# A change to a kernel

A Trainium2 kernel in Tile. Each change is traced through the code before it is run; then its result is given, and at the end why.

## The reference

~~~python
import numpy as np
import jax
import jax.numpy as jnp
def _softmax(x, axis=-1):
    return jax.nn.softmax(x, axis=axis)
def _gelu(x):
    return jax.nn.gelu(x, approximate=True)
def _silu(x):
    return jax.nn.silu(x)
def _sigmoid(x):
    return jax.nn.sigmoid(x)
def _layernorm(x, axis=-1, eps=1e-5):
    m = jnp.mean(x, axis=axis, keepdims=True)
    v = jnp.var(x, axis=axis, keepdims=True)
    return (x - m) / jnp.sqrt(v + eps)
def _scatter_add(tgt, idx, src, axis=0):
    return tgt.at[idx].add(src)
def _segment_sum(src, seg, n):
    return jax.ops.segment_sum(src, seg, n)
kernel_name = 'mk_adj_preln_d2_adj_512_1e29cc'
def setup_inputs(seed: int = 0):
    np.random.seed(seed)
    _w = jnp.asarray
    def _rec_inputs():
        import jax
        import jax.numpy as jnp
        _gk = jax.random.key(seed)
        x = -1.394e-06 + 0.9999 * jax.random.normal(jax.random.fold_in(_gk, 1), (64, 256, 512), jnp.float32)
        _a = jax.random.bernoulli(jax.random.fold_in(_gk, 2), 0.03125, (64, 256, 256))
        adj = _a.astype(jnp.int32)
        return x, adj
    x, adj = _rec_inputs()
    def _L0_gnn_setup():
        import jax, jax.numpy as jnp
        import numpy as np
        NEG_INF = -1000000000.0
        NEG_SLOPE = 0.2
        def gat_layer(x, mask, W, a_src, a_dst, bias, concat):
            B, N, _ = x.shape
            H, F = a_src.shape
            xl = (x @ W).reshape(B, N, H, F)
            asrc = jnp.einsum('bnhf,hf->bnh', xl, a_src)
            adst = jnp.einsum('bnhf,hf->bnh', xl, a_dst)
            e = jax.nn.leaky_relu(asrc[:, :, None, :] + adst[:, None, :, :], NEG_SLOPE)
            e = jnp.where(mask[..., None], e, NEG_INF)
            attn = jax.nn.softmax(e, axis=1)
            out = jnp.einsum('bsdh,bshf->bdhf', attn, xl)
            if concat:
                out = out.reshape(B, N, H * F)
            else:
                out = out.mean(axis=2)
            return out + bias
        key = jax.random.key(seed)
        ks = jax.random.split(key, 10)
        B, N, Din, Fh, H, Dout = (8, 1024, 512, 256, 4, 512)
        s = 0.05
        return {'adj': jax.random.randint(ks[0], (B, N, N), 0, 2, dtype=jnp.int32), 'x': jax.random.normal(ks[1], (B, N, Din), dtype=jnp.float32), 'W1': jax.random.normal(ks[2], (Din, H * Fh), dtype=jnp.float32) * s, 'att_src1': jax.random.normal(ks[3], (H, Fh), dtype=jnp.float32) * s, 'att_dst1': jax.random.normal(ks[4], (H, Fh), dtype=jnp.float32) * s, 'b1': jax.random.normal(ks[5], (H * Fh,), dtype=jnp.float32) * s, 'W2': jax.random.normal(ks[6], (H * Fh, Dout), dtype=jnp.float32) * s, 'att_src2': jax.random.normal(ks[7], (1, Dout), dtype=jnp.float32) * s, 'att_dst2': jax.random.normal(ks[8], (1, Dout), dtype=jnp.float32) * s, 'b2': jax.random.normal(ks[9], (Dout,), dtype=jnp.float32) * s}
    _L0_gnn_all = _L0_gnn_setup()
    _L0_gnn_in = {k: v for k, v in _L0_gnn_all.items() if k in ('W1', 'att_src1', 'att_dst1', 'b1', 'W2', 'att_src2', 'att_dst2', 'b2', )}
    del _L0_gnn_all
    def _L1_gnn_setup():
        import jax, jax.numpy as jnp
        import numpy as np
        NEG_INF = -1e+30
        NEG_SLOPE = 0.2
        key = jax.random.key(seed)
        k1, k2, k3, k4, k5 = jax.random.split(key, 5)
        B, N, D, H = (2, 2048, 512, 8)
        k = D // H
        return {'x': jax.random.normal(k1, (B, N, D), dtype=jnp.float32), 'A': jax.random.randint(k2, (B, N, N), 0, 2, dtype=jnp.int32), 'W_proj': jax.random.normal(k3, (D, D), dtype=jnp.float32) * (1.0 / np.sqrt(D)), 'W_att': jax.random.normal(k4, (H, 2 * k), dtype=jnp.float32) * (1.0 / np.sqrt(2 * k)), 'b_att': jax.random.normal(k5, (H,), dtype=jnp.float32) * 0.01}
    _L1_gnn_all = _L1_gnn_setup()
    _L1_gnn_in = {k: v for k, v in _L1_gnn_all.items() if k in ('W_proj', 'W_att', 'b_att', )}
    del _L1_gnn_all
    return {
        "x": x,
        "adj": adj,
        "L0_gnn_W1": _L0_gnn_in["W1"],
        "L0_gnn_att_src1": _L0_gnn_in["att_src1"],
        "L0_gnn_att_dst1": _L0_gnn_in["att_dst1"],
        "L0_gnn_b1": _L0_gnn_in["b1"],
        "L0_gnn_W2": _L0_gnn_in["W2"],
        "L0_gnn_att_src2": _L0_gnn_in["att_src2"],
        "L0_gnn_att_dst2": _L0_gnn_in["att_dst2"],
        "L0_gnn_b2": _L0_gnn_in["b2"],
        "L1_gnn_W_proj": _L1_gnn_in["W_proj"],
        "L1_gnn_W_att": _L1_gnn_in["W_att"],
        "L1_gnn_b_att": _L1_gnn_in["b_att"],
    }
def reference(x, adj, L0_gnn_W1, L0_gnn_att_src1, L0_gnn_att_dst1, L0_gnn_b1, L0_gnn_W2, L0_gnn_att_src2, L0_gnn_att_dst2, L0_gnn_b2, L1_gnn_W_proj, L1_gnn_W_att, L1_gnn_b_att):
    import jax
    import jax.numpy as jnp
    def _L0_gnn_ref(adj, x, W1, att_src1, att_dst1, b1, W2, att_src2, att_dst2, b2):
        import jax, jax.numpy as jnp
        import numpy as np
        NEG_INF = -1000000000.0
        NEG_SLOPE = 0.2
        def gat_layer(x, mask, W, a_src, a_dst, bias, concat):
            B, N, _ = x.shape
            H, F = a_src.shape
            xl = (x @ W).reshape(B, N, H, F)
            asrc = jnp.einsum('bnhf,hf->bnh', xl, a_src)
            adst = jnp.einsum('bnhf,hf->bnh', xl, a_dst)
            e = jax.nn.leaky_relu(asrc[:, :, None, :] + adst[:, None, :, :], NEG_SLOPE)
            e = jnp.where(mask[..., None], e, NEG_INF)
            attn = jax.nn.softmax(e, axis=1)
            out = jnp.einsum('bsdh,bshf->bdhf', attn, xl)
            if concat:
                out = out.reshape(B, N, H * F)
            else:
                out = out.mean(axis=2)
            return out + bias
        B, N, _ = adj.shape
        mask = (adj > 0) | jnp.eye(N, dtype=bool)[None]
        h = jax.nn.elu(gat_layer(x, mask, W1, att_src1, att_dst1, b1, concat=True))
        h = gat_layer(h, mask, W2, att_src2, att_dst2, b2, concat=False)
        return h
    def _L1_gnn_ref(x, A, W_proj, W_att, b_att):
        import jax, jax.numpy as jnp
        import numpy as np
        NEG_INF = -1e+30
        NEG_SLOPE = 0.2
        B, N, _ = x.shape
        H, two_k = W_att.shape
        k = two_k // 2
        xp = jnp.einsum('bnd,do->bno', x, W_proj)
        xh = xp.reshape(B, N, H, k).transpose(0, 2, 1, 3)
        a_src = jnp.einsum('bhnk,hk->bhn', xh, W_att[:, :k])
        a_dst = jnp.einsum('bhnk,hk->bhn', xh, W_att[:, k:])
        scores = a_src[:, :, :, None] + a_dst[:, :, None, :] + b_att[None, :, None, None]
        scores = jax.nn.leaky_relu(scores, negative_slope=NEG_SLOPE)
        mask = (A > 0)[:, None, :, :]
        scores = jnp.where(mask, scores, NEG_INF)
        att = jax.nn.softmax(scores, axis=-1)
        out = jax.nn.relu(jnp.einsum('bhij,bhjk->bhik', att, xh))
        return out.transpose(0, 2, 1, 3).reshape(B, N, H * k)
    h = jnp.maximum(_layernorm(x, axis=-1), 0.0)
    x = x + _L0_gnn_ref(adj, h, L0_gnn_W1, L0_gnn_att_src1, L0_gnn_att_dst1, L0_gnn_b1, L0_gnn_W2, L0_gnn_att_src2, L0_gnn_att_dst2, L0_gnn_b2)
    h = jnp.maximum(_layernorm(x, axis=-1), 0.0)
    x = x + _L1_gnn_ref(h, adj, L1_gnn_W_proj, L1_gnn_W_att, L1_gnn_b_att)
    return x
~~~

## The kernel

This version passes the check below.

~~~python
from contextlib import ExitStack
import concourse.bass as bass
import concourse.tile as tile
from concourse import mybir
from concourse.masks import make_identity
from concourse._compat import with_exitstack
F32 = mybir.dt.float32
BF16 = mybir.dt.bfloat16
I32 = mybir.dt.int32
AF = mybir.ActivationFunctionType
ALU = mybir.AluOpType
AX = mybir.AxisListType
PSUM = bass.MemoryType.PSUM
DRAM = bass.MemoryType.DRAM
P = 128
SLOPE = 0.2
EPS = 1e-5
NEG = -(2.0 ** 100)
FAR = 2.0 ** 57
OPEN = 2.0 ** 120
EVEN = 2.0 ** -80
def rows_of(ap: bass.AP, n: int) -> bass.AP:
    return bass.AP(tensor=ap.tensor, offset=ap.offset, ap=[[0, P], [1, n]])
class Product:
    def __init__(self, nc, ps_sum, ps_mm, work, lhs, rhs, put):
        self.nc, self.ps_sum, self.ps_mm, self.work, self.lhs, self.rhs, self.put = (
            nc, ps_sum, ps_mm, work, lhs, rhs, put)
        self.nk, self.n = rhs.shape[2], rhs.shape[3]
    def product(self, to, i, first, last):
        for c in range(self.nk):
            self.nc.tensor.matmul(to[:, :self.n], self.lhs[:, i, c, :], self.rhs[:, i, c, :],
                                  start=(first and c == 0), stop=(last and c == self.nk - 1),
                                  skip_group_check=True)
    def kept(self, name):
        s = self.work.tile([P, 268], F32, name=name)
        self.nc.scalar.activation(s[:, :self.n], self.sum[:, :self.n], AF.Copy)
        return s
    def p1(self):
        self.sum = self.ps_sum.tile([P, 512], F32, name="sum")
        self.product(self.sum, 0, True, False)
        self.s1 = self.kept("s1")
    def p2(self):
        pm = self.ps_mm.tile([P, 512], F32, name="pm")
        self.product(pm, 1, True, True)
        self.put(0, 0, pm, self.s1)
    def p5(self):
        self.pm = self.ps_mm.tile([P, 512], F32, name="pm")
        self.product(self.pm, 3, True, False)
    def p6(self):
        self.product(self.sum, 2, False, False)
        self.u2 = self.kept("u2")
    def p7(self):
        self.product(self.sum, 4, False, False)
        self.u3 = self.kept("u3")
    def c22(self):
        self.put(1, 1, self.pm, self.u3)
    def p4(self):
        self.product(self.sum, 5, False, True)
        self.put(1, 0, self.sum, None)
    def p3(self):
        self.product(self.pm, 6, False, True)
        self.put(0, 1, self.pm, self.u2)
@with_exitstack
def short_path(ctx, tc, flags, x, adj, w1, att_src1, att_dst1, b1, w2, att_src2, att_dst2, b2, w_proj, w_att,
               b_att, out):
    nc = tc.nc
    B, N, D = x.shape
    H1, F1 = att_src1.shape
    HF = H1 * F1
    D2 = w2.shape[1]
    H3 = w_att.shape[0]
    K3 = w_att.shape[1] // 2
    T = N // P
    DC = D // P
    HC = HF // P
    G = 4
    Q = 256
    assert N == 2 * P and D == D2 == H3 * K3 == 2 * Q and H1 == G and H3 == 2 * G and F1 == Q and T == 2
    const = ctx.enter_context(tc.tile_pool(name="const", bufs=1))
    io = ctx.enter_context(tc.tile_pool(name="io", bufs=2))
    work = ctx.enter_context(tc.tile_pool(name="work", bufs=2))
    small = ctx.enter_context(tc.tile_pool(name="small", bufs=4))
    dram = ctx.enter_context(tc.tile_pool(name="dram", bufs=4, space=DRAM))
    ps_sum = ctx.enter_context(tc.tile_pool(name="ps_sum", bufs=2, space=PSUM))
    ps_mm = ctx.enter_context(tc.tile_pool(name="ps_mm", bufs=4, space=PSUM))
    ps_tr = ctx.enter_context(tc.tile_pool(name="ps_tr", bufs=2, space=PSUM))
    ctx.enter_context(tc.manual_schedule())
    ident = const.tile([P, P], F32, name="ident")
    make_identity(nc, ident)
    eye = const.tile([P, T, N], BF16, name="eye")
    nc.vector.memset(eye, 0.0)
    for t in range(T):
        nc.vector.tensor_copy(eye[:, t, t * P:(t + 1) * P], ident)
    ones = const.tile([P, 1], F32, name="ones")
    nc.vector.memset(ones, 1.0)
    neg_half = const.tile([P, T], F32, name="neg_half")
    nc.vector.memset(neg_half, -0.5)
    ends = const.tile([P, 2, B], F32, name="ends")
    L1, L2, L3 = 4, 1, 2 * G
    w1_sb = [const.tile([P, 7, DC // 2, L1 + Q], F32, name="w1a_sb"),
             const.tile([P, 7, DC // 2, Q], F32, name="w1b_sb")]
    w2_sb = const.tile([P, 7, HC // 2, L2 + Q], F32, name="w2_sb")
    wp_sb = const.tile([P, 7, DC // 2, L3 + Q], F32, name="wp_sb")
    b1_sb = const.tile([P, HF], F32, name="b1_sb")
    b2_sb = const.tile([P, D2], F32, name="b2_sb")
    batt_sb = const.tile([P, H3], F32, name="batt_sb")
    xl1 = const.tile([P, T, H1, L1 + Q + 1], F32, name="xl1")
    xl2 = const.tile([P, T, 2, L2 + Q + 1], F32, name="xl2")
    xl3 = const.tile([P, T, H3, K3 + 1], F32, name="xl3")
    lg3 = const.tile([P, T, 2, L3], F32, name="lg3")
    nc.gpsimd.memset(xl1[:, :, :, L1 + Q:], 1.0)
    nc.gpsimd.memset(xl2[:, :, :, L2 + Q:], 1.0)
    nc.gpsimd.memset(xl3[:, :, :, K3:], 1.0)
    class Norm:
        def __init__(self):
            self.stats = small.tile([P, T, 6], F32, name="stats")
            self.mv = small.tile([P, T, 2], F32, name="mv")
        def part(self, src, t):
            nc.vector.bn_stats(self.stats[:, t, :], src[:, t, :])
            nc.vector.bn_aggr(self.mv[:, t, :], self.stats[:, t, :])
        def end(self):
            ve = small.tile([P, 2, T], F32, name="ve")
            nc.vector.tensor_scalar(ve[:, 0, :], self.mv[:, :, 1], EPS, None, ALU.add)
            nc.vector.tensor_scalar(ve[:, 1, :], self.mv[:, :, 0], -1.0, None, ALU.mult)
            rstd = small.tile([P, T], F32, name="rstd")
            nc.gpsimd.tensor_tensor(rstd, ve[:, 0, :], neg_half, ALU.pow)
            off = small.tile([P, T], F32, name="off")
            nc.gpsimd.tensor_tensor(off, ve[:, 1, :], rstd, ALU.mult)
            return rstd, off
    def norm(src, rstd, off):
        h = work.tile([P, T, D], F32, name="h", bufs=1)
        for t in range(T):
            nc.scalar.activation(h[:, t, :], src[:, t, :], AF.Relu, bias=off[:, t:t + 1],
                                 scale=rstd[:, t:t + 1])
        return h
    def turn(h, c, pt):
        for k in range(2):
            for t in range(T):
                nc.tensor.transpose(pt[:, k, t * P:(t + 1) * P], h(t, c + k), ident)
    def away(h):
        kept = dram.tile([T, 4, P, P], F32, name="kept_h")
        nc.sync.dma_start(kept.rearrange("t a p e -> p t a e"), h.rearrange("p t (a e) -> p t a e", a=4))
        nc.sync.dma_start(h, kept.rearrange("t a (j q) e -> (a j) t (q e)", q=4))
    def back(h, a):
        for t in range(T):
            nc.vector.transpose(a[:, 4 * t:4 * t + 2].rearrange("p r k (j q) -> p q (r k) j", q=4),
                                h[:, t].rearrange("p (q c i) -> p q c i", q=4, c=4))
    def left(a, nk):
        a11, a12, s2, s1, s3, a22, s4 = (a[:, i] for i in range(7))
        nc.gpsimd.tensor_tensor(s1, s3, a22, ALU.add)
        nc.gpsimd.tensor_tensor(s2, s1, a11, ALU.subtract)
        nc.gpsimd.tensor_tensor(s3, s3, a11, ALU.subtract)
        nc.gpsimd.tensor_tensor(s4, a12, s2, ALU.subtract)
    def left_of(h, gone):
        a = work.tile([P, 7, DC // 2, P], F32, name="hs")
        if gone:
            back(h, a)
        else:
            for r in range(2):
                pt = ps_tr.tile([P, 2, N], F32, name="pt")
                turn(lambda t, c: h[:, t, c * P:(c + 1) * P], 2 * r, pt)
                nc.scalar.activation(a[:, r:r + 5:4], pt.rearrange("p k (t q) -> p t k q", t=T), AF.Copy)
        left(a, DC // 2)
        return a
    def spread(w, heads):
        kept = dram.tile([heads, P, T], F32, name=f"kept{heads}")
        nc.sync.dma_start(kept.rearrange("h p t -> p h t"), w)
        rows = []
        for h in range(0, heads, 2):
            k = min(2, heads)
            bc = work.tile([P, k, P, T], F32, name=f"bc{k}", bufs=3 * k - 2)
            nc.sync.dma_start(bc.rearrange("p h q t -> p (h q t)"), rows_of(kept[h:h + k], k * N))
            rows += [bc[:, i].rearrange("p q t -> p t q") for i in range(k)]
        return rows
    def total(dst, pm, add):
        if add is None:
            nc.scalar.activation(dst, pm, AF.Copy)
        else:
            nc.vector.tensor_tensor(dst, pm, add, ALU.add)
    def put1(i):
        at, n = (0, L1 + Q) if i == 0 else (L1, Q)
        def put(t, half, pm, add):
            total(xl1[:, t, 2 * i + half, at:at + n], pm[:, :n], add if add is None else add[:, :n])
        return put
    def put2(t, half, pm, add):
        n = L2 + Q
        total(xl2[:, t, half, :n], pm[:, :n], add if add is None else add[:, :n])
    def put3(t, half, pm, add):
        def heads(s):
            return s[:, L3:L3 + Q].rearrange("p (h k) -> p h k", h=G)
        total(lg3[:, t, half, :], pm[:, :L3], add if add is None else add[:, :L3])
        total(xl3[:, t, half * G:(half + 1) * G, :K3], heads(pm), add if add is None else heads(add))
    def exps(ex, n, a, o):
        for i, of, by in ((2, o, SLOPE - 1.0), (0, a, 1.0), (1, a, SLOPE)):
            nc.scalar.activation(ex(slice(i * n, (i + 1) * n)), of, AF.Exp, scale=by)
    def weigh(dst, bc, xw, yw, mask, op):
        wy = work.tile([P, T, P], F32, name="wy", bufs=3)
        nc.scalar.activation(wy, bc, AF.Copy, scale=yw)
        nc.vector.scalar_tensor_tensor(dst, wy.rearrange("p t q -> p (t q)"), xw, mask, ALU.max, op)
    class Graph:
        def __init__(self, b):
            self.b = b
        def load(self):
            self.xs = io.tile([P, T, D], F32, name="xs")
            nc.sync.dma_start(self.xs, x[self.b].rearrange("(t p) d -> p t d", p=P))
            self.ad = io.tile([P, T, N], I32, name="ad")
            nc.sync.dma_start(self.ad, adj[self.b].rearrange("(t p) n -> p t n", p=P))
        def masks(self):
            self.mask = work.tile([P, T, N], BF16, name="mask")
            nc.vector.scalar_tensor_tensor(self.mask, self.ad, 0.0, eye, ALU.is_gt, ALU.max)
            a01 = self.a01 = work.tile([P, T, N], BF16, name="a01", bufs=1)
            nc.vector.tensor_scalar(a01, self.ad, 0.0, None, ALU.is_gt)
            deg = small.tile([P, T], F32, name="deg")
            nc.vector.tensor_reduce(deg, a01, AX.X, ALU.add)
            none = small.tile([P, T], F32, name="none")
            nc.vector.tensor_scalar(none, deg, 0.5, EVEN, ALU.is_lt, ALU.mult)
            for t in range(T):
                nc.vector.tensor_scalar(a01[:, t, :], a01[:, t, :], OPEN, none[:, t:t + 1], ALU.mult, ALU.add)
        def stats1(self):
            n = Norm()
            for t in range(T):
                n.part(self.xs, t)
            self.ro = n.end()
            exs = self.exs = small.tile([P, 6 * (H1 + 1 + H3)], F32, name="exs")
            self.ex1 = exs[:, :6 * H1].rearrange("p (i t) -> p i t", t=T)
            self.ex2 = exs[:, 6 * H1:6 * (H1 + 1)].rearrange("p (i t) -> p i t", t=T)
            self.ex3 = exs[:, 6 * (H1 + 1):].rearrange("p (i h t) -> p i h t", i=3, t=T)
        def norm1(self):
            self.h = norm(self.xs, *self.ro)
        def bias(self):
            nc.gpsimd.tensor_tensor(self.xs, self.xs, b2_sb[:, None, :].to_broadcast([P, T, D]), ALU.add)
        def away1(self):
            away(self.h)
        def turn1(self):
            a = left_of(self.h, True)
            self.m1 = [Product(nc, ps_sum, ps_mm, work, a, w1_sb[i], put1(i)) for i in range(2)]
            self.e = {}
        def cap3(self):
            self.cap = work.tile([P, T, N], BF16, name="cap")
            for s in range(T):
                nc.sync.dma_start_transpose(self.cap[:, :, s * P:(s + 1) * P], self.a01[:, s, :])
        def exp1(self):
            exps(lambda sl: self.ex1[:, sl].rearrange("p h t -> p t h"), H1, xl1[:, :, 0, :L1], xl1[:, :, 1, :L1])
            self.bc1 = spread(self.ex1[:, 2 * H1:], H1)
            self.zt = [work.tile([P, HF], F32, name=f"z{t}", bufs=1) for t in range(T)]
        def edges1(self, h):
            e = self.e[1, h] = work.tile([P, T, N], F32, name="e", bufs=8)
            for s in range(T):
                weigh(e[:, s, :], self.bc1[h], self.ex1[:, h, s:s + 1], self.ex1[:, H1 + h, s:s + 1],
                      self.mask[:, s, :], ALU.mult)
        def gat1(self, g, t):
            self.pms = []
            for h in (2 * g, 2 * g + 1):
                pm = ps_mm.tile([P, 512], F32, name="pm")
                for s in range(T):
                    nc.tensor.matmul(pm[:, :Q + 1], self.e[1, h][:, s, t * P:(t + 1) * P], xl1[:, s, h, L1:],
                                     start=(s == 0), stop=(s == T - 1))
                self.pms.append((h, pm))
        def out1(self, g, t):
            z = self.zt[t]
            for h, pm in self.pms:
                r = small.tile([P, 1], F32, name="r1")
                nc.vector.reciprocal(r, pm[:, Q:Q + 1])
                sl = slice(h * F1, (h + 1) * F1)
                nc.vector.scalar_tensor_tensor(z[:, sl], pm[:, :Q], r, b1_sb[:, sl], ALU.mult, ALU.add)
            ez = work.tile([P, 2 * F1], F32, name="ez")
            nc.scalar.activation(ez, z[:, 2 * g * F1:2 * (g + 1) * F1], AF.Relu, scale=-1.0)
            nc.scalar.activation(ez, ez, AF.Exp, scale=-1.0)
            self.e["ez", g, t] = ez
        def elu1(self, g, t):
            z = self.zt[t][:, 2 * g * F1:2 * (g + 1) * F1]
            nc.vector.scalar_tensor_tensor(z, self.e["ez", g, t], -1.0, z, ALU.add, ALU.max)
        def turn2(self, r, k):
            if r == 0 and k == 0:
                self.a2 = work.tile([P, 7, HC // 2, P], F32, name="h1s", bufs=1)
                self.m2 = Product(nc, ps_sum, ps_mm, work, self.a2, w2_sb, put2)
            pt = ps_tr.tile([P, 2, N], F32, name="pt")
            turn(lambda t, c: self.zt[t][:, c * P:(c + 1) * P], 4 * r + 2 * k, pt)
            nc.scalar.activation(self.a2[:, r:r + 5:4, 2 * k:2 * k + 2], pt.rearrange("p k (t q) -> p t k q", t=T),
                                 AF.Copy)
            if r == 1 and k == 1:
                left(self.a2, HC // 2)
        def exp2(self):
            exps(lambda sl: self.ex2[:, sl].rearrange("p h t -> p t h"), 1, xl2[:, :, 0, :L2], xl2[:, :, 1, :L2])
            self.bc2 = spread(self.ex2[:, 2:3], 1)
        def edges2(self):
            e = self.e[2] = work.tile([P, T, N], F32, name="e", bufs=8)
            for s in range(T):
                weigh(e[:, s, :], self.bc2[0], self.ex2[:, 0, s:s + 1], self.ex2[:, 1, s:s + 1],
                      self.mask[:, s, :], ALU.mult)
        def gat2(self, t):
            if t == 0:
                self.x2 = work.tile([P, T, D], F32, name="x2")
            self.pms = []
            for half in range(2):
                pm = ps_mm.tile([P, 512], F32, name="pm")
                n = Q + 1 - half
                for s in range(T):
                    nc.tensor.matmul(pm[:, :n], self.e[2][:, s, t * P:(t + 1) * P], xl2[:, s, half, L2:L2 + n],
                                     start=(s == 0), stop=(s == T - 1))
                self.pms.append(pm)
        def out2(self, t):
            r = small.tile([P, 1], F32, name="r2")
            nc.vector.reciprocal(r, self.pms[0][:, Q:Q + 1])
            for half in range(2):
                sl = slice(half * Q, (half + 1) * Q)
                nc.vector.scalar_tensor_tensor(self.x2[:, t, sl], self.pms[half][:, :Q], r, self.xs[:, t, sl],
                                               ALU.mult, ALU.add)
        def stats3(self, t):
            if t == 0:
                self.n3 = Norm()
            self.n3.part(self.x2, t)
            if t == T - 1:
                self.ro = self.n3.end()
        def norm3(self):
            self.h = norm(self.x2, *self.ro)
        def turn3(self):
            self.m3 = Product(nc, ps_sum, ps_mm, work, left_of(self.h, False), wp_sb, put3)
        def exp3(self):
            nc.vector.tensor_tensor(lg3[:, :, :, :G], lg3[:, :, :, :G],
                                    batt_sb.rearrange("p (a h) -> p a h", a=2)[:, None].to_broadcast([P, T, 2, G]),
                                    ALU.add)
            for i, at, by in ((2, G, SLOPE - 1.0), (0, 0, 1.0), (1, 0, SLOPE)):
                nc.scalar.activation(self.ex3[:, i].rearrange("p (a h) t -> p t a h", a=2), lg3[:, :, :, at:at + G],
                                     AF.Exp, scale=by)
            self.bc3 = spread(self.ex3[:, 2], H3)
        def edges3(self, h):
            e = self.e[3, h] = work.tile([P, T, N], F32, name="e", bufs=8)
            for s in range(T):
                weigh(e[:, s, :], self.bc3[h], self.ex3[:, 0, h, s:s + 1], self.ex3[:, 1, h, s:s + 1],
                      self.cap[:, s, :], ALU.min)
        def gat3(self, a, t):
            pm = self.pm = ps_mm.tile([P, 512], F32, name="pm")
            pv = pm[:, :G * (K3 + 1)].rearrange("p (h k) -> p h k", h=G)
            for h in range(G):
                for s in range(T):
                    nc.tensor.matmul(pv[:, h, :], self.e[3, a * G + h][:, s, t * P:(t + 1) * P],
                                     xl3[:, s, a * G + h, :], start=(s == 0), stop=(s == T - 1))
        def out3(self, a, t):
            pv = self.pm[:, :G * (K3 + 1)].rearrange("p (h k) -> p h k", h=G)
            r = small.tile([P, G, 1], F32, name="r3")
            nc.vector.reciprocal(r, pv[:, :, K3:])
            o = work.tile([P, G, K3], F32, name="o", bufs=4)
            nc.vector.scalar_tensor_tensor(o, pv[:, :, :K3], 0.0, r.to_broadcast([P, G, K3]), ALU.max, ALU.mult)
            to = self.x2[:, t, a * Q:(a + 1) * Q]
            nc.gpsimd.tensor_tensor(to, to, o.rearrange("p h k -> p (h k)"), ALU.add)
        def range(self):
            nc.vector.tensor_reduce(ends[:, 0, self.b:self.b + 1], self.exs, AX.X, ALU.max)
            nc.vector.tensor_reduce(ends[:, 1, self.b:self.b + 1], self.exs, AX.X, ALU.min)
        def store(self):
            nc.sync.dma_start(out[self.b].rearrange("(t p) d -> p t d", p=P), self.x2)
    graphs = [Graph(b) for b in range(B)]
    def blocks(w):
        return ((w[:, 0], w[:, 3]), (w[:, 1], w[:, 6]))
    def bring(w, src, at, r, by, squares=False):
        nk, n = w.shape[2], w.shape[3]
        for half in range(2):
            dst = blocks(w)[r][half][:, :, n - Q:]
            cols = src[:, at + half * Q:at + (half + 1) * Q]
            if squares:
                for a in range(4):
                    by[half].dma_start(dst[32 * a:32 * (a + 1)], cols[a * P:(a + 1) * P].rearrange(
                        "(c i) f -> i c f", c=4)[:, r * nk:(r + 1) * nk])
            else:
                by[half].dma_start(dst, cols.rearrange("(c p) f -> p c f", p=P)[:, r * nk:(r + 1) * nk])
    def right(w):
        b11, b21, t2, t1, t3, t4, b22 = (w[:, i] for i in range(7))
        for dst, p, m in ((t3, t1, b22), (t1, t1, b11), (t2, b22, t1), (t4, b21, t2)):
            nc.vector.tensor_tensor(dst, p, m, ALU.subtract)
            yield
    def dot(dst, u, v):
        prod = work.tile([P, Q], F32, name="wy", bufs=3)
        nc.vector.tensor_tensor_reduce(prod, u, v, 1.0, 0.0, ALU.mult, ALU.add, dst)
    att1 = [work.tile([P, H1, F1], F32, name="x2") for i in range(2)]
    att2 = [work.tile([P, D2], F32, name="e", bufs=8) for i in range(2)]
    va2 = small.tile([P, HC, 2, 2], F32, name="va2", bufs=1)
    graphs[0].load()
    nc.scalar.dma_start(att1[0].rearrange("p h f -> p (h f)"), rows_of(att_src1, HF))
    for r in range(2):
        for i in range(2):
            bring(w1_sb[i], w1, 2 * Q * i, r, (nc.sync, nc.scalar), squares=True)
        if r == 0:
            nc.scalar.dma_start(att1[1].rearrange("p h f -> p (h f)"), rows_of(att_dst1, HF))
    graphs[0].stats1()
    graphs[0].norm1()
    graphs[0].away1()
    nc.sync.dma_start(b2_sb, rows_of(b2, D2))
    for a, src in zip(att2, (att_src2, att_dst2)):
        nc.sync.dma_start(a, rows_of(src, D2))
    bring(w2_sb, w2, 0, 0, (nc.sync, nc.sync))
    nc.sync.dma_start(b1_sb, rows_of(b1, HF))
    bring(w2_sb, w2, 0, 1, (nc.sync, nc.sync))
    nc.sync.dma_start(batt_sb, rows_of(b_att, H3))
    for r in range(2):
        bring(wp_sb, w_proj, 0, r, (nc.sync, nc.sync))
    for r in range(2):
        for s in range(2):
            for h in range(H1):
                for c in range(2):
                    dot(blocks(w1_sb[0])[r][s][:, c, h:h + 1], blocks(w1_sb[h // 2])[r][h % 2][:, c, -Q:], att1[s][:, h, :])
            if r == 1 and s == 0:
                graphs[0].turn1()
    for _ in right(w1_sb[0]):
        pass
    def weights_for_0():
        yield from right(w1_sb[1])
        graphs[0].masks()
        graphs[0].bias()
        for r in range(2):
            for c in range(4):
                for s in range(2):
                    for half in range(2):
                        dot(va2[:, 4 * r + c, s, half:half + 1], blocks(w2_sb)[r][half][:, c, -Q:],
                            att2[s][:, half * Q:(half + 1) * Q])
                    yield
        for r in range(2):
            for s in range(2):
                v = va2[:, 4 * r:4 * r + 4, s]
                nc.vector.tensor_tensor(blocks(w2_sb)[r][s][:, :, 0:1], v[:, :, 0:1], v[:, :, 1:2], ALU.add)
            yield
        yield from right(w2_sb)
    def weights_for_1():
        att3 = work.tile([P, H3, 2 * K3], F32, name="x2")
        nc.sync.dma_start(att3.rearrange("p h f -> p (h f)"), rows_of(w_att, H3 * 2 * K3))
        yield
        for c in range(DC):
            for s in range(2):
                for half in range(2):
                    blk = blocks(wp_sb)[c // 2][half][:, c % 2, -Q:].rearrange("p (h k) -> p h k", h=G)
                    prod = work.tile([P, G, K3], F32, name="o", bufs=4)
                    nc.gpsimd.tensor_tensor(prod, blk, att3[:, half * G:(half + 1) * G, s * K3:(s + 1) * K3],
                                            ALU.mult)
                    nc.vector.tensor_reduce(blocks(wp_sb)[c // 2][half][:, c % 2, (1 - s) * G:(2 - s) * G], prod, AX.X,
                                            ALU.add)
                yield
        yield from right(wp_sb)
    order = """
        -1 exp2, -2 edges3 0, 0 m1a p2, 0 m1a p5, -2 edges3 1, 0 m1a p6, -2 edges3 2, 0 m1b p1,
        -2 edges3 3, 0 m1a p7, 0 m1a c22, -2 edges3 4, 0 m1b p2, 0 m1a p4, 0 m1a p3, 0 exp1, -2 edges3 5,
        -2 gat3 0 0, -2 out3 0 0, 0 m1b p6, -1 edges2, -2 edges3 6, 0 m1b p5, -2 gat3 0 1, -2 out3 0 1, -2 edges3 7,
        0 m1b p7, 0 m1b c22, -1 gat2 0, -1 out2 0, -1 stats3 0, 0 edges1 0, 0 m1b p4, 0 m1b p3,
        -1 gat2 1, 0 edges1 1, -1 out2 1, 0 edges1 2, 0 edges1 3, 1 load, 0 gat1 0 0, 0 out1 0 0, -2 gat3 1 0,
        -2 out3 1 0, 0 cap3, -1 stats3 1, 0 gat1 0 1, -1 norm3, 0 out1 0 1, -2 gat3 1 1, 0 elu1 0 0, -2 out3 1 1, -2 store,
        0 gat1 1 0, 0 out1 1 0, -1 turn3, 0 elu1 0 1, 0 gat1 1 1, 0 out1 1 1, 0 elu1 1 0, 0 elu1 1 1,
        -1 m3 p1, 1 stats1, -1 m3 p2, 0 turn2 0 0, 0 turn2 0 1, -1 m3 p5, -1 m3 p6, 0 turn2 1 0, 0 turn2 1 1,
        1 norm1, 1 away1, 0 m2 p1, -1 m3 p7, -1 m3 c22, 1 masks, 0 m2 p2, -1 m3 p4, -1 m3 p3, -1 exp3,
        -2 range, 0 m2 p6, 0 m2 p5, 1 turn1, 0 m2 p7, 0 m2 c22, 1 m1a p1, 0 m2 p4, 1 bias, 0 m2 p3
    """
    graphs[0].m1[0].p1()
    order = [item.split() for item in order.split(",")]
    later = {0: (weights_for_0(), "turn2"), 1: (weights_for_1(), "turn3")}
    for r in range(B + 2):
        pieces, by = later.get(r, (iter(()), ""))
        for off, what, *args in order:
            b = r + int(off)
            if not 0 <= b < B:
                continue
            if what == by:
                for _ in pieces:
                    pass
            of = graphs[b]
            if what in ("m1a", "m1b"):
                of = of.m1["ab".index(what[2])]
                what = args.pop(0)
            elif what in ("m2", "m3"):
                of = getattr(of, what)
                what = args.pop(0)
            getattr(of, what)(*map(int, args))
            next(pieces, None)
    top = small.tile([P, 4], F32, name="top")
    nc.vector.tensor_reduce(top[:, 0:1], ends[:, 0, :], AX.X, ALU.max)
    nc.vector.tensor_reduce(top[:, 1:2], ends[:, 1, :], AX.X, ALU.min)
    nc.vector.tensor_scalar(top[:, 2:3], top[:, 0:1], FAR, None, ALU.is_gt)
    nc.vector.tensor_scalar(top[:, 3:4], top[:, 1:2], 1.0 / FAR, None, ALU.is_lt)
    pf = ps_tr.tile([P, 2, N], F32, name="pt")
    nc.tensor.matmul(pf[:2, 0, 0:1], top[:, 2:4], ones, start=True, stop=True)
    pair = small.tile([2, 1], F32, name="pair")
    nc.vector.tensor_copy(pair, pf[:2, 0, 0:1])
    pf = ps_tr.tile([P, 2, N], F32, name="pt")
    nc.tensor.matmul(pf[:1, 0, 0:1], pair, ones[:2, :], start=True, stop=True)
    nc.vector.tensor_scalar(flags, pf[:1, 0, 0:1], 0.5, float(B), ALU.is_gt, ALU.mult)
@with_exitstack
def general_path(ctx, tc, count, x, adj, w1, att_src1, att_dst1, b1, w2, att_src2, att_dst2, b2, w_proj, w_att,
                 b_att, out):
    nc = tc.nc
    B, N, D = x.shape
    H1, F1 = att_src1.shape
    HF = H1 * F1
    D2 = w2.shape[1]
    H3 = w_att.shape[0]
    K3 = w_att.shape[1] // 2
    T = N // P
    DC = D // P
    HC = HF // P
    FC = F1 // P
    G = 4
    const = ctx.enter_context(tc.tile_pool(name="g_const", bufs=1))
    work = ctx.enter_context(tc.tile_pool(name="g_work", bufs=1))
    small = ctx.enter_context(tc.tile_pool(name="g_small", bufs=2))
    ps_mm = ctx.enter_context(tc.tile_pool(name="g_ps_mm", bufs=3, space=PSUM))
    ps_tr = ctx.enter_context(tc.tile_pool(name="g_ps_tr", bufs=2, space=PSUM))
    ps_bc = ctx.enter_context(tc.tile_pool(name="g_ps_bc", bufs=1, space=PSUM))
    ps_co = ctx.enter_context(tc.tile_pool(name="g_ps_co", bufs=1, space=PSUM))
    def norm_relu_t(src):
        stats = small.tile([P, T, 6], F32, name="stats")
        mv = small.tile([P, T, 2], F32, name="mv")
        for t in range(T):
            nc.vector.bn_stats(stats[:, t, :], src[:, t, :])
            nc.vector.bn_aggr(mv[:, t, :], stats[:, t, :])
        ve = small.tile([P, T], F32, name="ve")
        nc.vector.tensor_scalar(ve, mv[:, :, 1], EPS, None, ALU.add)
        rstd = small.tile([P, T], F32, name="rstd")
        nc.gpsimd.tensor_tensor(rstd, ve, neg_half, ALU.pow)
        h = work.tile([P, T, D], F32, name="h")
        for t in range(T):
            nc.vector.tensor_scalar(h[:, t, :], src[:, t, :], mv[:, t, 0:1], rstd[:, t:t + 1],
                                    ALU.subtract, ALU.mult)
        hT = work.tile([P, DC, N], F32, name="hT")
        for c in range(DC):
            pt = ps_tr.tile([P, 2, N], F32, name="pt")
            for t in range(T):
                nc.tensor.transpose(pt[:, 0, t * P:(t + 1) * P], h[:, t, c * P:(c + 1) * P], ident)
            nc.scalar.activation(hT[:, c, :], pt[:, 0, :], AF.Relu)
        return hT
    def project(lhsT, n_c, w_sb, width, wa, n_a, name):
        xl = work.tile([P, T, width], F32, name=name)
        ab = small.tile([P, T, n_a], F32, name=name + "_ab")
        pa = ps_co.tile([P, T, 2 * H3], F32, name="pa")
        for t in range(T):
            for f0 in range(0, width, 512):
                pm = ps_mm.tile([P, 512], F32, name="pm")
                for c in range(n_c):
                    nc.tensor.matmul(pm, lhsT[:, c, t * P:(t + 1) * P], w_sb[:, c, f0:f0 + 512],
                                     start=(c == 0), stop=(c == n_c - 1))
                nc.vector.tensor_copy(xl[:, t, f0:f0 + 512], pm)
            for c in range(n_c):
                nc.tensor.matmul(pa[:, t, :n_a], lhsT[:, c, t * P:(t + 1) * P], wa[:, c, :],
                                 start=(c == 0), stop=(c == n_c - 1))
        nc.vector.tensor_copy(ab, pa[:, :, :n_a])
        return xl, ab
    def scores(free, own, mask, heads, normalised):
        bc = ps_bc.tile([P, G, N], F32, name="bc")
        for h in range(heads):
            for t in range(T):
                nc.tensor.transpose(bc[:, h, t * P:(t + 1) * P],
                                    free[:, t, h:h + 1].to_broadcast([P, P]), ident)
        es, rden = [], []
        for t in range(T):
            e = work.tile([P, heads, N], F32, name=f"e_{heads}_{t}")
            top = small.tile([P, G], F32, name="top")
            for h in range(heads):
                nc.vector.tensor_tensor_reduce(e[:, h, :], bc[:, h, :], mask[:, t, :], 1.0, -3.0e38,
                                               ALU.add, ALU.max, top[:, h:h + 1])
            v = small.tile([P, 4, G], F32, name="v")
            o, tp = own[:, t, :], top[:, :heads]
            z, m, c1, c2 = (v[:, i, :heads] for i in range(4))
            nc.vector.tensor_tensor(z, tp, o, ALU.add)
            nc.vector.scalar_tensor_tensor(m, z, SLOPE, z, ALU.mult, ALU.max)
            nc.vector.tensor_tensor(c1, o, m, ALU.subtract)
            nc.vector.scalar_tensor_tensor(c2, o, SLOPE, m, ALU.mult, ALU.subtract)
            den = small.tile([P, G], F32, name="den")
            for h in range(heads):
                y = work.tile([P, N], F32, name="y")
                nc.scalar.activation(y, e[:, h, :], AF.Identity, bias=c2[:, h:h + 1], scale=SLOPE)
                nc.vector.scalar_tensor_tensor(e[:, h, :], e[:, h, :], c1[:, h:h + 1], y, ALU.add, ALU.max)
                nc.scalar.activation(e[:, h, :], e[:, h, :], AF.Exp, accum_out=den[:, h:h + 1])
            r = small.tile([P, G], F32, name=f"rden{t}")
            nc.vector.reciprocal(r[:, :heads], den[:, :heads])
            if normalised:
                nc.vector.tensor_tensor(e, e, r[:, :heads, None].to_broadcast([P, heads, N]), ALU.mult)
            es.append(e)
            rden.append(r)
        return es, rden
    def turned(es, heads):
        eT = []
        for f in range(T):
            et = work.tile([P, heads, N], F32, name=f"eT_{heads}_{f}")
            for h in range(heads):
                pt = ps_tr.tile([P, 2, N], F32, name="pt")
                for t in range(T):
                    nc.tensor.transpose(pt[:, 0, t * P:(t + 1) * P], es[t][:, h, f * P:(f + 1) * P], ident)
                nc.vector.tensor_copy(et[:, h, :], pt[:, 0, :])
            eT.append(et)
        return eT
    def folded(dst, w, a, heads, width):
        prod = work.tile([P, HF], F32, name="z")
        pv = prod[:, :heads * width].rearrange("p (h f) -> p h f", h=heads)
        nc.gpsimd.tensor_tensor(pv, w.rearrange("p (h f) -> p h f", h=heads), a, ALU.mult)
        nc.vector.tensor_reduce(dst, pv, AX.X, ALU.add)
    with tc.If(count > 0):
        ident = const.tile([P, P], F32, name="g_ident")
        make_identity(nc, ident)
        off_diag = const.tile([P, T, N], F32, name="off_diag")
        nc.gpsimd.memset(off_diag, 1.0)
        for t in range(T):
            blk = off_diag[:, t, t * P:(t + 1) * P]
            nc.gpsimd.affine_select(out=blk, in_=blk, compare_op=ALU.not_equal, fill=0.0,
                                    base=0, pattern=[[-1, P]], channel_multiplier=1)
        neg_half = const.tile([P, T], F32, name="g_neg_half")
        nc.vector.memset(neg_half, -0.5)
        w1_sb = const.tile([P, DC, HF], F32, name="g_w1")
        w2_sb = const.tile([P, HC, D2], F32, name="g_w2")
        wp_sb = const.tile([P, DC, D], F32, name="g_wp")
        nc.sync.dma_start(w1_sb, w1.rearrange("(c p) f -> p c f", p=P))
        nc.sync.dma_start(w2_sb, w2.rearrange("(c p) f -> p c f", p=P))
        nc.sync.dma_start(wp_sb, w_proj.rearrange("(c p) f -> p c f", p=P))
        b1_sb = const.tile([P, HC], F32, name="g_b1")
        nc.gpsimd.dma_start(b1_sb, b1.rearrange("(c p) -> p c", p=P), allow_slow_non_contiguous=True)
        b2_sb = const.tile([P, D2], F32, name="g_b2")
        nc.gpsimd.dma_start(b2_sb, rows_of(b2, D2))
        batt_sb = const.tile([P, H3], F32, name="g_batt")
        nc.gpsimd.dma_start(batt_sb, rows_of(b_att, H3))
        wa1 = const.tile([P, DC, 2 * H1], F32, name="wa1")
        wa2 = const.tile([P, HC, 2], F32, name="wa2")
        wa3 = const.tile([P, DC, 2 * H3], F32, name="wa3")
        att1 = [const.tile([P, H1, F1], F32, name=f"g_att1_{i}") for i in range(2)]
        att2 = const.tile([P, 2, D2], F32, name="g_att2")
        att3 = const.tile([P, H3, 2 * K3], F32, name="g_att3")
        for a, src in ((att1[0], att_src1), (att1[1], att_dst1), (att3, w_att)):
            nc.gpsimd.dma_start(a.rearrange("p h f -> p (h f)"), rows_of(src, a.shape[1] * a.shape[2]))
        for s, src in enumerate((att_src2, att_dst2)):
            nc.gpsimd.dma_start(att2[:, s, :], rows_of(src, D2))
        for s in range(2):
            for c in range(DC):
                folded(wa1[:, c, s * H1:(s + 1) * H1], w1_sb[:, c, :], att1[s], H1, F1)
                folded(wa3[:, c, s * H3:(s + 1) * H3], wp_sb[:, c, :], att3[:, :, s * K3:(s + 1) * K3], H3, K3)
            for c in range(HC):
                folded(wa2[:, c, s:s + 1], w2_sb[:, c, :], att2[:, s:s + 1, :], 1, D2)
        with tc.For_i(0, B, 1) as b:
            xs = work.tile([P, T, D], F32, name="xs")
            nc.sync.dma_start(xs, x[bass.ds(b, 1)].rearrange("o (t p) d -> p (o t) d", p=P))
            ad = work.tile([P, T, N], I32, name="ad")
            nc.sync.dma_start(ad, adj[bass.ds(b, 1)].rearrange("o (t p) n -> p (o t) n", p=P))
            mask = work.tile([P, T, N], F32, name="mask")
            nc.vector.tensor_scalar(mask, ad, 0.0, NEG, ALU.is_le, ALU.mult)
            maskT = work.tile([P, T, N], F32, name="maskT")
            pt = ps_tr.tile([P, 2, N], F32, name="pt")
            for t in range(T):
                for s in range(T):
                    nc.tensor.transpose(pt[:, t, s * P:(s + 1) * P], mask[:, s, t * P:(t + 1) * P], ident)
            nc.vector.tensor_tensor(maskT, pt, off_diag, ALU.mult)
            hT = norm_relu_t(xs)
            nc.vector.tensor_tensor(xs, xs, b2_sb[:, None, :].to_broadcast([P, T, D]), ALU.add)
            xl, ab = project(hT, DC, w1_sb, HF, wa1, 2 * H1, "xl1")
            es, _ = scores(ab[:, :, :H1], ab[:, :, H1:], maskT, H1, True)
            eT = turned(es, H1)
            h1T = work.tile([P, HC, N], F32, name="h1T")
            for h in range(H1):
                for k in range(FC):
                    pm = ps_mm.tile([P, 512], F32, name="pm")
                    ex = work.tile([P, N], F32, name="ex")
                    c = h * FC + k
                    for s in range(T):
                        nc.tensor.matmul(pm[:, :N], xl[:, s, c * P:(c + 1) * P], eT[s][:, h, :],
                                         start=(s == 0), stop=(s == T - 1))
                    nc.scalar.activation(ex, pm[:, :N], AF.Exp, bias=b1_sb[:, c:c + 1])
                    nc.vector.tensor_scalar(ex, ex, -1.0, 0.0, ALU.add, ALU.min)
                    nc.vector.scalar_tensor_tensor(h1T[:, c, :], pm[:, :N], b1_sb[:, c:c + 1], ex,
                                                   ALU.add, ALU.max)
            xl, ab = project(h1T, HC, w2_sb, D2, wa2, 2, "xl2")
            es, rden = scores(ab[:, :, 0:1], ab[:, :, 1:2], maskT, 1, False)
            eT = turned(es, 1)
            x2 = work.tile([P, T, D], F32, name="x2")
            for t in range(T):
                pm = ps_mm.tile([P, 512], F32, name="pm")
                for s in range(T):
                    nc.tensor.matmul(pm, eT[s][:, 0, t * P:(t + 1) * P], xl[:, s, :],
                                     start=(s == 0), stop=(s == T - 1))
                nc.vector.scalar_tensor_tensor(x2[:, t, :], pm, rden[t][:, 0:1], xs[:, t, :], ALU.mult, ALU.add)
            hT = norm_relu_t(x2)
            xl, ab = project(hT, DC, wp_sb, D, wa3, 2 * H3, "xl3")
            own = small.tile([P, T, H3], F32, name="own")
            nc.vector.tensor_tensor(own, ab[:, :, :H3], batt_sb[:, None, :].to_broadcast([P, T, H3]), ALU.add)
            o = work.tile([P, T, H3, K3], F32, name="o")
            for g in range(0, H3, G):
                es, rden = scores(ab[:, :, H3 + g:H3 + g + G], own[:, :, g:g + G], mask, G, False)
                eT = turned(es, G)
                for t in range(T):
                    pm = ps_mm.tile([P, 512], F32, name="pm")
                    pv = pm[:, :G * K3].rearrange("p (h k) -> p h k", h=G)
                    for h in range(G):
                        for s in range(T):
                            nc.tensor.matmul(pv[:, h, :], eT[s][:, h, t * P:(t + 1) * P],
                                             xl[:, s, (g + h) * K3:(g + h + 1) * K3],
                                             start=(s == 0), stop=(s == T - 1))
                    nc.vector.scalar_tensor_tensor(o[:, t, g:g + G, :], pv, 0.0,
                                                   rden[t][:, :, None].to_broadcast([P, G, K3]),
                                                   ALU.max, ALU.mult)
            of = o.rearrange("p t h k -> p t (h k)")
            nc.vector.tensor_tensor(of, of, x2, ALU.add)
            nc.sync.dma_start(out[bass.ds(b, 1)].rearrange("o (t p) d -> p (o t) d", p=P), of)
@with_exitstack
def gat_layers(ctx, tc, *args):
    nc = tc.nc
    pool = ctx.enter_context(tc.tile_pool(name="flags", bufs=1))
    flags = pool.tile([1, 1], I32, name="flags")
    short_path(tc, flags, *args)
    B = args[0].shape[0]
    count = nc.values_load(flags[0:1, 0:1], min_val=0, max_val=B)
    general_path(tc, count, *args)
_INS = ['x', 'adj', 'L0_gnn_W1', 'L0_gnn_att_src1', 'L0_gnn_att_dst1', 'L0_gnn_b1', 'L0_gnn_W2',
        'L0_gnn_att_src2', 'L0_gnn_att_dst2', 'L0_gnn_b2', 'L1_gnn_W_proj', 'L1_gnn_W_att', 'L1_gnn_b_att']
def kernel(**inputs):
    import numpy as _np
    import concourse.bacc as _bacc
    from concourse.bass_utils import run_bass_kernel_spmd as _run
    nc = _bacc.Bacc("TRN2", target_bir_lowering=False, num_devices=1)
    arrays, args = {}, []
    for name in _INS:
        a = _np.ascontiguousarray(inputs[name])
        arrays[f"in_{name}_dram"] = a
        args.append(nc.dram_tensor(f"in_{name}_dram", a.shape, mybir.dt.from_np(a.dtype), kind="ExternalInput").ap())
    shape = arrays["in_x_dram"].shape
    args.append(nc.dram_tensor("out_0_dram", shape, F32, kind="ExternalOutput").ap())
    with tile.TileContext(nc) as tc:
        gat_layers(tc, *args)
    r = _run(nc, [arrays], core_ids=[0])
    return r.results[0]["out_0_dram"]
~~~

## The check

Each version is built for the chip and then run in the instruction-level simulator with its race detector on. The run must end, and the outputs must be finite and agree with the reference within bounds. A version can fail by a data race, a semaphore race, a deadlock, NaN or inf, wrong values, a read of memory that it has not written, or a refusal by the build. The simulator fills memory that was never written with NaN and refuses most reads of bytes that still belong to an earlier tile. Tile gives a tile its slot at its first write; tiles of one tag take their slots in the order in which the code first writes them, while other ready work may be reordered; a deadlock over slots is found when the kernel is built. The race detector takes semaphore waits and drains, with what follows from them, as order. Queue order serves between TensorE's matmuls and transposes, except in the row-tile case below; on another engine it does not order a compute instruction's write after an earlier compute instruction's read, whatever the distance. It also counts as data races, when nothing orders them, two engines on one PSUM bank and 32-partition quadrant, reads included; two matmuls from different row tiles of one tiling mode into one bank and quadrant; and two Pool instructions in which different Q7 cores both read or both write the same 16 partitions, the cores being counted from each operand's start partition. A wait on an engine's compute instruction covers its earlier compute instructions. Most reads of SBUF or PSUM bytes last written under another tensor's name are refused, padding included.

## Change 1, to the kernel above

~~~diff
--- before.py
+++ after.py
@@ -96,6 +96,7 @@
     neg_half = const.tile([P, T], F32, name="neg_half")
     nc.vector.memset(neg_half, -0.5)
     ends = const.tile([P, 2, B], F32, name="ends")
+    degs = const.tile([P, B, T], F32, name="degs")
     L1, L2, L3 = 4, 1, 2 * G
     w1_sb = [const.tile([P, 7, DC // 2, L1 + Q], F32, name="w1a_sb"),
              const.tile([P, 7, DC // 2, Q], F32, name="w1b_sb")]
@@ -119,13 +120,12 @@
             nc.vector.bn_stats(self.stats[:, t, :], src[:, t, :])
             nc.vector.bn_aggr(self.mv[:, t, :], self.stats[:, t, :])
         def end(self):
-            ve = small.tile([P, 2, T], F32, name="ve")
-            nc.vector.tensor_scalar(ve[:, 0, :], self.mv[:, :, 1], EPS, None, ALU.add)
-            nc.vector.tensor_scalar(ve[:, 1, :], self.mv[:, :, 0], -1.0, None, ALU.mult)
             rstd = small.tile([P, T], F32, name="rstd")
-            nc.gpsimd.tensor_tensor(rstd, ve[:, 0, :], neg_half, ALU.pow)
+            nc.gpsimd.tensor_scalar(rstd, self.mv[:, :, 1], EPS, None, ALU.add)
+            nc.gpsimd.tensor_tensor(rstd, rstd, neg_half, ALU.pow)
             off = small.tile([P, T], F32, name="off")
-            nc.gpsimd.tensor_tensor(off, ve[:, 1, :], rstd, ALU.mult)
+            nc.gpsimd.tensor_scalar(off, self.mv[:, :, 0], -1.0, None, ALU.mult)
+            nc.gpsimd.tensor_tensor(off, off, rstd, ALU.mult)
             return rstd, off
     def norm(src, rstd, off):
         h = work.tile([P, T, D], F32, name="h", bufs=1)
@@ -209,13 +209,10 @@
             self.mask = work.tile([P, T, N], BF16, name="mask")
             nc.vector.scalar_tensor_tensor(self.mask, self.ad, 0.0, eye, ALU.is_gt, ALU.max)
             a01 = self.a01 = work.tile([P, T, N], BF16, name="a01", bufs=1)
-            nc.vector.tensor_scalar(a01, self.ad, 0.0, None, ALU.is_gt)
-            deg = small.tile([P, T], F32, name="deg")
-            nc.vector.tensor_reduce(deg, a01, AX.X, ALU.add)
-            none = small.tile([P, T], F32, name="none")
-            nc.vector.tensor_scalar(none, deg, 0.5, EVEN, ALU.is_lt, ALU.mult)
+            nc.vector.tensor_scalar(a01, self.ad, 0.0, OPEN, ALU.is_gt, ALU.mult)
             for t in range(T):
-                nc.vector.tensor_scalar(a01[:, t, :], a01[:, t, :], OPEN, none[:, t:t + 1], ALU.mult, ALU.add)
+                junk = work.tile([P, N], BF16, name="junk", bufs=1)
+                nc.scalar.activation(junk, a01[:, t, :], AF.Copy, scale=1.0 / OPEN, accum_out=degs[:, self.b, t:t + 1])
         def stats1(self):
             n = Norm()
             for t in range(T):
~~~

### Trace

**Step 1. Hunks.**
- Hunk 1 adds `degs`, F32 `[P, B, T]`, to the `const` pool: 64 × 2 × 4 = 512 B per partition.
- Hunk 2 removes tag `ve` and its two Vector instructions. `rstd` and `off` now each get a Pool `tensor_scalar` followed by an in-place Pool `tensor_tensor`.
- Hunk 3 makes `a01` in one Vector instruction, `(ad > 0) * OPEN`. It removes `deg`, `none` and the two-trip loop that added `none[:, t:t + 1]`. It adds tag `junk` (BF16, bufs=1) and a ScalarE Copy with `accum_out=degs[:, self.b, t:t + 1]`.

**Step 2. Does the growth still fit?** Partition bytes, rounded up to 32, before the change:
- const: ident 512, eye 1024, ones 32, neg_half 32, ends 512, w1a 14560, w1b 14336, w2 28800, wp 14784, b1 4096, b2 2048, batt 32, xl1 8352, xl2 4128, xl3 4160, lg3 128. Sum 97536.
- io: 2 × (4096 + 2048) = 12288.
- work: s1, u2, u3 6528; h 4096; hs 14336; h1s 14336; bc2 8192; bc1 1024; wy 3072; mask 2048; a01 1024; cap 2048; z0, z1 8192; e 16384; ez 4096; x2 8192; o 4096. Sum 97664.
- small: stats 256; mv, ve, rstd, off, deg, none 768; exs 1280; r1, r2, r3 384; va2 128; top, pair 256. Sum 3072.
- flags 32.

The total is 210592. The change adds 512 + 512 and removes 3 × 128, giving 211232. The Trainium skill's SBUF page puts the usable size at about 208 KiB, so about 1,600 B stay free. The general path's pools open only after `short_path` returns and its pools close.

**Step 3. Are the new Pool operations legal and ordered?** `self.mv[:, :, 1]` is SBUF F32 `[P, 2]`, written by `bn_aggr` for t=0 and t=1 before `end()` runs. No PSUM operand is involved. `rstd` gets var + EPS, then `pow` with `neg_half`; `off` gets -mean, then times `rstd`. These are the same values as before: rstd and -mean·rstd. All operands start at partition 0, so core k touches its own 16 partitions in each instruction. The read after write through `rstd` is a tracked tile dependency, and an in-place elementwise operation reads each element before writing it. For graph 0 and graph 63 the addresses differ only by slot. `small` has 4 slots for `rstd`, and `norm` consumes them soon after. The hunk computes what it replaced.

**Step 4. Is the ScalarE instruction sound?** `a01` holds 0 or 2^120, both exact in BF16. The scale `1.0 / OPEN` is 2^-120, a normal fp32 number. Each product is 0 or 1 and the F32 accumulator sums up to 256 of them. `accum_out` is F32 in SBUF, as in the general path's Exp. Trips t=0 and t=1 write `degs[:, b, 0:1]` and `degs[:, b, 1:2]`, and b=63 ends at column 127, within 128. The second `junk` takes the slot of the first, both accesses being ScalarE writes that Tile orders by the release. The single `a01` slot for the next graph waits for this ScalarE read as well as for `cap3`'s transposing DMA. In `order`, `0 cap3` comes before `1 masks`, so no wait points forward and no cycle appears.

**Step 5. Who reads `degs`?** The printed kernel has no reader. `range` reduces `self.exs`; the final `top` block reads `ends[:, 0, :]` and `ends[:, 1, :]`; `flags` comes only from `top[:, 2:4]`. So the degree is recorded and never influences `count`. A write without a reader is no fault by itself, but it raises the question of what now treats a row of degree 0.

**Step 6. What did the removed code do for such a row?** Before, `none` was `(deg < 0.5) * EVEN`, so an empty row had `a01` = 2^-80 in all 256 columns. In `edges3`, `min(max(wy, xw), 2^-80)` made every weight 2^-80, giving the uniform mean that the reference's softmax yields over 256 scores of -1e30. Now an empty row i has `a01[i, :]` = 0.

**Step 7. Follow degree 0 through layer 3.** `cap3` transposes, so `cap[:, s, i]` = 0 for s=0 and s=1. `weigh(..., self.cap[:, s, :], ALU.min)` computes `max(wy, xw)`, which is positive as a product of exponentials, then min with 0, giving 0. So `e[:, s, i]` = 0 for all 8 heads. In `gat3`, each matmul adds 0 times finite `xl3` values, including the ones column at K3. Thus `pv[i, h, :64]` = 0 and `pv[i, h, 64]` = 0. In `out3`, `nc.vector.reciprocal(r, pv[:, :, K3:])` gives 1/0 = inf, and `scalar_tensor_tensor(o, pv, 0.0, r, ALU.max, ALU.mult)` gives 0 × inf = NaN. The Pool add puts it into `x2`, and `store` writes it to `out`.

**Step 8. Do the inputs hold such a row?** `adj` is Bernoulli(0.03125) with 256 entries per row and no forced diagonal. The chance of an empty row is (31/32)^256 ≈ e^-8.13 ≈ 2.95e-4. There are 64 × 256 = 16384 rows, so about 4.8 are expected, and the chance of none is about 0.8 %. Layers 1 and 2 are safe because `self.mask` takes `eye` by `ALU.max`. Layer 3 uses `adj` alone.

**Step 9. Could the general path overwrite the NaN?** It runs only under `tc.If(count > 0)`. `count` is set when an exponential exceeds 2^57 or falls below 2^-57. The `exs` values depend on the logits and not on the layer-3 degree. The degree-0 node's `x2` is formed before the NaN, so its exponentials are ordinary. The passing design reserves that path for extreme values, and nothing in the diff feeds it.

**Step 10. Weighing.** Space, Pool arithmetic, ScalarE accumulation and slot order all close. The remaining fault does not depend on the schedule: a node without neighbours divides by a zero denominator, and `degs`, which could have signalled it, is unread. The forecast is a NaN or inf from `out3` in the first graph that holds an empty row.

Verdict before the run: it produces NaN or inf (chance of passing: 3 in 100).

### Result

The version produced NaN or inf.

~~~text
NonfiniteError: r3_6648 has 256 nonfinite elements, 0.78125%
~~~

## Trying a fix

Step 7 found this fault. The name r3 is its reciprocal's tile. Of the 128 × 4 × 64 = 32768 elements of `r.to_broadcast([P, G, K3])`, 256 are 4 × 64, or 0.78125%: one empty row's inf in four heads, read before `o` turns NaN.

~~~diff
--- before.py
+++ after.py
@@ -210,5 +210,5 @@
             nc.vector.scalar_tensor_tensor(self.mask, self.ad, 0.0, eye, ALU.is_gt, ALU.max)
             a01 = self.a01 = work.tile([P, T, N], BF16, name="a01", bufs=1)
-            nc.vector.tensor_scalar(a01, self.ad, 0.0, OPEN, ALU.is_gt, ALU.mult)
+            nc.vector.tensor_scalar(a01, self.ad, OPEN, EVEN, ALU.mult, ALU.max)
             for t in range(T):
                 junk = work.tile([P, N], BF16, name="junk", bufs=1)
~~~

The 0/1 adjacency gives a cap of 2^120 or 2^-80, so an empty row again has 256 equal weights and denominator 2^-72. In other rows each absent edge adds at most 2^-80, against real weights of at least 2^-57 within the range guard. The degree sum stays exact, since 2^-200 underflows to 0. No tile or instruction is added; the int32 multiply and the unread `degs` are the small remaining risks. Chance of passing: 93 in 100.

The patched version passed the check.

The pass confirms that the 2^-80 floor is enough, and that the Pool arithmetic and the space hold. The ScalarE instruction also runs without a fault, but its sums go only to the unread `degs`, so their values were not checked. The patched version was not run on a chip. The patch cures the fault and keeps the change. It gives up the exact zero of an absent edge, and the `> 0` test in `a01`: entries above 1 distort `degs`, and from 256 the cap overflows. `degs` stays unread.

## Why change 1 failed

The decisive rule comes from the reference: a row of `adj` without an edge gets -1e30 in every column, so its softmax is the uniform mean. Before the change `none` gave such a row `EVEN` and protected the reciprocal. A chip would be harmed too (not run): with all weights 0 the numerator is 0, and no reciprocal turns that into the mean.

The trace in hindsight. The forecast before the first run was right, by the true cause. Steps 6 to 8 decided it and, but for one phrase of step 7 named below, hold: the lost 2^-80, the zero denominator, and about 4.8 expected empty rows (16384 × 2.95e-4, recounted).

The space total of step 2 recounts to 211232 B, about 1,600 B under the limit of about 212,800, and the patch leaves it as it is.

Step 1 is false in "removes `deg`, `none` and the two-trip loop": `for t in range(T):` stays and only its body is replaced. Step 7 is false in "positive as a product of exponentials": `wy` is a product, while `xw` is a single exponential; the maximum is positive all the same.

The failing run fits an empty row, but left open the doubts on Pool arithmetic and `accum_out`. The patched version keeps those lines and passed.

To carry over. When a change removes a small term from a softmax mask, ask what it gave to a row with no allowed entry, whether the inputs can hold such a row, and whether anything reads the value that replaces it.
